# A change to a kernel

A Trainium2 kernel in raw Bass. Each change is traced through the code before it is run; then its result is given, and at the end why.

## The inputs

From the reference program:

~~~python
kernel_name = 'mk_adj_resnorm_d2_adj_r2_2051e1'
_drawn_inputs = setup_inputs
def setup_inputs(seed: int=0):
    np.random.seed(seed)
    _w = jnp.asarray
    def _rec_inputs():
        import jax
        import jax.numpy as jnp
        _gk = jax.random.key(seed)
        x = -0.000929 + 1 * jax.random.normal(jax.random.fold_in(_gk, 1), (8192, 64), jnp.float32)
        _a = jax.random.bernoulli(jax.random.fold_in(_gk, 2), 0.000976562, (8192, 8192))
        _a = jnp.logical_or(_a, jnp.swapaxes(_a, -1, -2))
        _a = jnp.logical_or(_a, jnp.eye(8192, dtype=bool))
        _af = _a.astype(jnp.float32)
        _af = _af * jax.random.uniform(jax.random.fold_in(_gk, 3), (8192, 8192), jnp.float32, 0.05, 0.0423436)
        adj = _af
        return (x, adj)
    x, adj = _rec_inputs()
    def _L0_gnn_setup():
        import jax, jax.numpy as jnp
        import numpy as np
        N, F_IN, F_OUT, K = (8192, 64, 64, 3)
        key = jax.random.key(seed)
        k1, k2, k3, k4 = jax.random.split(key, 4)
        x = jax.random.normal(k1, (N, F_IN), dtype=jnp.float32)
        L_tilde = jax.random.normal(k2, (N, N), dtype=jnp.float32) / np.float32(np.sqrt(N))
        stdv = 1.0 / np.sqrt(F_OUT)
        weights = jax.random.uniform(k3, (K + 1, F_IN, F_OUT), dtype=jnp.float32, minval=-stdv, maxval=stdv)
        bias = jax.random.uniform(k4, (F_OUT,), dtype=jnp.float32, minval=-stdv, maxval=stdv)
        return {'x': x, 'L_tilde': L_tilde, 'weights': weights, 'bias': bias}
    _L0_gnn_all = _L0_gnn_setup()
    _L0_gnn_in = {k: v for k, v in _L0_gnn_all.items() if k in ('weights', 'bias')}
    del _L0_gnn_all
    def _L1_gnn_setup():
        import jax, jax.numpy as jnp
        import numpy as np
        N = 5000
        DIM = 64
        F_CONST = 1.0
        B_CONST = 0.1
        R_CONST = 0.01
        key = jax.random.key(seed)
        k1, k2 = jax.random.split(key)
        t = jnp.zeros((1,), dtype=jnp.float32)
        x = jax.random.uniform(k1, (N, DIM), dtype=jnp.float32)
        A = jax.random.uniform(k2, (N, N), dtype=jnp.float32)
        return {'t': t, 'x': x, 'A': A}
    _L1_gnn_all = _L1_gnn_setup()
    _L1_gnn_in = {k: v for k, v in _L1_gnn_all.items() if k in ('t',)}
    del _L1_gnn_all
    return {'x': x, 'adj': adj, 'L0_gnn_weights': _L0_gnn_in['weights'], 'L0_gnn_bias': _L0_gnn_in['bias'], 'L1_gnn_t': _L1_gnn_in['t']}
def setup_inputs(seed=0):
    import zlib
    import numpy as np
    out = dict(_drawn_inputs(seed))
    spreads = {}
    factors = {}
    for name, (base, spread) in spreads.items():
        noise = np.random.default_rng([zlib.crc32(name.encode()), seed]).standard_normal(out[name].shape)
        drawn = base * np.exp(spread * noise) if base else spread * noise
        out[name] = jnp.asarray(drawn.astype(out[name].dtype))
    for name, factor in factors.items():
        out[name] = (out[name] * factor).astype(out[name].dtype)
    return out
~~~

## The kernel

This version passes the check below. Lines that stand in the diff are not repeated here, as marked.

~~~python
from contextlib import ExitStack
import concourse.bass as bass
from concourse import mybir
P = 128
ALU = mybir.AluOpType
F32 = mybir.dt.float32
F32R = mybir.dt.float32r
# ... lines 8 to 14 stand in the diff
NOW = (0, 1, 0, 1)
DIAGONAL = (DOWN, DOWN3)
class Row:
# ... lines 18 to 47 stand in the diff
    if isinstance(row.n, int) and row.n <= first:
        yield from range(max(1, row.n))
        return
    yield from range(first)
    with eng.Fori(first, row.n) as k:
        yield k
def at(k, position):
    return isinstance(k, int) and k == position
def column(row, k, nb):
    if row.sweep == DOWN:
        return (row.r + 1 + k) % nb
    if row.sweep == UP2:
        return (nb - 1) - k
    if row.sweep == DOWN3:
        return k
    return row.r + 1 + k
class Count:
    def __init__(self, eng, name, top, start=0):
        self.eng, self.top = eng, top
        self.reg = eng.alloc_register(name)
        eng.reg_mov(self.reg, start)
    def value(self):
        return self.eng.snap(self.reg, min_val=0, max_val=self.top)
    def add(self, by=1):
        self.eng.reg_add(self.reg, self.reg, by)
def chebyshev_program(nc: bass.Bass, a_blocks, x_rows, x_cols, weights, bias, out):
    nb, _, _, _, wide = a_blocks.shape
    tiles = wide // P
    half = tiles // 2
    feat = x_cols.shape[0]
    off_diagonal = nb * (nb - 1)
    assert feat == 64 and wide == 512 and (off_diagonal // 2) % SLOTS == 0
    many = 4 * nb * nb * tiles
    with ExitStack() as ctx:
        def sb(name, shape, dtype=F32):
            return ctx.enter_context(nc.sbuf_tensor(name, shape, dtype))
        def psum(name, shape):
            return ctx.enter_context(nc.psum_tensor(name, shape, F32))
        def sem(name):
            return ctx.enter_context(nc.semaphore(name))
        a_ring = sb("a_ring", [P, SLOTS, tiles * wide])
        a_diag = sb("a_diag", [P, 2, tiles * wide])
        a_high = sb("a_high", [P, 2, tiles * wide], F32R)
        a_low = sb("a_low", [P, 2, tiles * wide], F32R)
        operand = sb("operand", [P, nb, tiles, 2, 2, feat], F32R)
        staged = sb("staged", [P, tiles, 2, 2 * feat], F32R)
        cols = sb("cols", [P, nb, wide])
        natural = sb("natural", [P, nb, tiles, feat])
# ... lines 96 to 105 stand in the diff
        s_const = sem("s_const")
        s_ident = sem("s_ident")
        s_opinit = sem("s_opinit")
        s_slot = [sem(f"s_slot{i}") for i in range(SLOTS)]
        s_landed = sem("s_landed")
        s_diag = sem("s_diag")
        s_high = sem("s_high")
        s_low = sem("s_low")
        s_high_d = sem("s_high_d")
        s_low_d = sem("s_low_d")
        s_staged_a = sem("s_staged_a")
        s_staged_p = sem("s_staged_p")
        s_tile = sem("s_tile")
        s_zeroed = sem("s_zeroed")
        s_turnin = sem("s_turnin")
        s_turned = sem("s_turned")
        s_result = sem("s_result")
        s_bank = sem("s_bank")
# ... lines 124 to 129 stand in the diff
            quads = Count(sp, "quads", many)
            former = Count(sp, "former", many)
            row_at, col_at, edge = (sp.alloc_register(name) for name in ("row_at", "col_at", "edge"))
            sp.reg_mov(row_at, 0)
            sp.reg_mov(col_at, 1)
            def step(sweep):
                if sweep == DOWN:
                    sp.reg_add(col_at, col_at, 1)
                    sp.reg_alu(col_at, col_at, nb, op=ALU.mod)
                    sp.reg_alu(edge, col_at, row_at, op=ALU.is_equal)
                    sp.reg_add(row_at, row_at, edge)
                    sp.reg_add(col_at, col_at, edge)
                    sp.reg_add(col_at, col_at, edge)
                    sp.reg_alu(col_at, col_at, nb, op=ALU.mod)
                elif sweep == UP2:
                    sp.reg_alu(col_at, col_at, 1, op=ALU.subtract)
                    sp.reg_alu(edge, col_at, row_at, op=ALU.is_equal)
                    sp.reg_alu(row_at, row_at, edge, op=ALU.subtract)
                    sp.reg_alu(row_at, row_at, 0, op=ALU.max)
                    sp.reg_alu(edge, edge, nb, op=ALU.mult)
                    sp.reg_alu(col_at, col_at, edge, op=ALU.max)
                    sp.reg_alu(col_at, col_at, nb - 1, op=ALU.min)
                elif sweep == DOWN3:
                    sp.reg_add(col_at, col_at, 1)
                    sp.reg_alu(edge, col_at, row_at, op=ALU.is_equal)
                    sp.reg_add(row_at, row_at, edge)
                    sp.reg_alu(edge, edge, -nb, op=ALU.mult)
                    sp.reg_add(col_at, col_at, edge)
                    sp.reg_alu(col_at, col_at, 0, op=ALU.max)
                else:
                    sp.reg_add(col_at, col_at, 1)
                    sp.reg_alu(edge, col_at, nb, op=ALU.is_equal)
                    sp.reg_add(row_at, row_at, edge)
                    sp.reg_alu(col_at, col_at, nb, op=ALU.mod)
                    sp.reg_alu(edge, edge, row_at, op=ALU.mult)
                    sp.reg_add(col_at, col_at, edge)
                    sp.reg_alu(edge, edge, 1, op=ALU.min)
                    sp.reg_add(col_at, col_at, edge)
            def quad(sweep, first=False):
                q, f = quads.value(), former.value()
                for s in range(SLOTS):
                    if not first or s == SLOTS - 1:
                        oldest = (s + 1) % SLOTS
                        sp.wait_ge(s_slot[oldest], 16 * (q if oldest else q + 1))
                        sp.sem_inc(s_landed, 1)
                    if not first:
                        sp.wait_ge(s_low, f * (SLOTS * 2) + (s + 1) * 2)
                    r = sp.snap(row_at, min_val=0, max_val=nb - 1)
                    c = sp.snap(col_at, min_val=0, max_val=nb - 1)
                    sp.dma_start(a_ring[:, s, :],
                                 a_blocks[r, c].rearrange("p t i -> p (t i)")).then_inc(s_slot[s], 16)
                    step(sweep)
                quads.add()
                if not first:
                    former.add()
            quad(DOWN, first=True)
            with sp.Fori(1, off_diagonal // SLOTS) as _q:
                quad(DOWN)
            triangle = off_diagonal // 2 // SLOTS
            for sweep, start in ((UP2, (nb - 2, nb - 1)), (DOWN3, (1, 0)), (LAST, (0, 1))):
                sp.reg_mov(row_at, start[0])
                sp.reg_mov(col_at, start[1])
                with sp.Fori(0, triangle) as _q:
                    quad(sweep)
            for s in range(1, SLOTS):
                sp.wait_ge(s_slot[s], 16 * (off_diagonal // SLOTS + 3 * triangle))
                sp.sem_inc(s_landed, 1)
            sp.wait_ge(s_out, 16 * nb)
        @block.scalar
        def _(act):
            def load_diagonal(r, place):
                act.dma_start(a_diag[:, place, :], a_blocks[r, r].rearrange("p t i -> p (t i)")
                              ).then_inc(s_diag, 16)
            for c in range(4):
                part = slice(c * nb // 4, (c + 1) * nb // 4)
                act.dma_start(natural[:, part], x_rows[:, part]).then_inc(s_x[c], 16)
            act.dma_start(cols[feat:P], x_cols.rearrange("f (b i) -> f b i", i=wide)).then_inc(s_const, 16)
# ... lines 207 to 213 stand in the diff
            act.dma_start(turn_w[feat:P, 2, 0:feat], weights[2]).then_inc(s_const, 16)
            total = Count(act, "total", many)
            ring = Count(act, "ring", many)
            slot_no = Count(act, "slot_no", SLOTS - 1)
            diag = Count(act, "diag", many)
            loads = Count(act, "loads", many)
            closed = Count(act, "closed", many)
            norms = Count(act, "norms", many)
            freed = Count(act, "freed", many)
            tile_freed = Count(act, "tile_freed", many)
            col_at = act.alloc_register("col_at")
            handled = [0]
            def round_block(source, ready, done):
                high = a_high[:, total.value() % 2, :]
                for g in range(2):
                    if handled[0] >= 2:
                        act.wait_ge(s_tile, freed.value() + (g + 1) * half)
                    if g == 0:
                        act.wait_ge(*ready())
                    part = slice(g * half * wide, (g + 1) * half * wide)
# ... lines 234 to 247 stand in the diff
                handled[0] += 1
            def diagonal_block(first):
                if first:
                    loads.add()
# ... lines 252 to 274 stand in the diff
                        act.wait_ge(s_opinit, 1)
# ... lines 276 to 327 stand in the diff
            for row in rows(pool, nb):
                for k in blocks(pool, row):
                    if at(k, row.use_at) and row.before:
                        sweep, before = row.before
                        closed.add()
# ... lines 333 to 350 stand in the diff
            ring = Count(pe, "ring", many)
# ... lines 352 to 358 stand in the diff
                y = count.value()
                for t in range(tiles):
                    if t % half == 0:
                        pe.wait_ge(split, y * 2 + (t // half + 1))
                    pe.wait_ge(s_staged_a if t < half else s_staged_p, x * half + (t % half + 1))
# ... lines 364 to 381 stand in the diff
                bank, bank_before = number % 2, (number + 1) % 2
                if row.before:
                    pe.wait_ge(s_bank, banks.value())
                    banks.add()
                for k in blocks(pe, row):
# ... lines 387 to 398 stand in the diff
                row_no.add()
            turn(LAST, 4 * nb)
        @block.vector
        def _(dve):
            nc.vector.memset(operand[:, :, :, :, 1, :].bitcast(F32), 0.0)
            for c in range(4):
                part = slice(c * nb // 4, (c + 1) * nb // 4)
                dve.wait_ge(s_x[c], 16)
                nc.vector.tensor_copy(operand[:, part, :, 0, 0, :], natural[:, part])
                dve.drain()
                last = nc.vector.tensor_tensor(operand[:, part, :, 1, 0, :], natural[:, part],
                                               operand[:, part, :, 0, 0, :], ALU.subtract)
            last.then_inc(s_opinit, 1)
            dve.sem_inc(s_bank, 1)
            total = Count(dve, "total", many)
            ring = Count(dve, "ring", many)
            slot_no = Count(dve, "slot_no", SLOTS - 1)
            diag = Count(dve, "diag", many)
            loads = Count(dve, "loads", many)
            row_no = Count(dve, "row_no", many)
            norms = Count(dve, "norms", many)
            halves = (slice(0, feat), slice(feat, P))
            def split_block(source, count, ready, done):
                x, y = total.value(), count.value()
                for g in range(2):
                    part = slice(g * half * wide, (g + 1) * half * wide)
                    dve.wait_ge(ready, y * 2 + (g + 1))
                    nc.vector.tensor_tensor(a_low[:, x % 2, part], source[:, part],
# ... lines 427 to 451 stand in the diff
                mine, other = halves[now], halves[1 - now]
                if sweep in DIAGONAL:
                    nc.vector.tensor_copy(turn_in[other], cols[other, r])
# ... lines 455 to 460 stand in the diff
                    nc.vector.scalar_tensor_tensor(out=turn_in[mine], in0=acc[mine, bank], scalar=2.0,
                                                   in1=cols[mine, r], op0=ALU.mult, op1=ALU.add
                                                   ).then_inc(s_turnin, 1)
            def store_operand(r, side, value):
                nc.vector.tensor_copy(operand[:, r, :, 0, side, :], value)
# ... lines 466 to 504 stand in the diff
                if sweep in (DOWN, UP2):
                    nc.vector.scalar_tensor_tensor(out=cols[other, r], in0=acc[other, bank], scalar=2.0,
                                                   in1=cols[other, r], op0=ALU.mult, op1=ALU.subtract)
                    nc.vector.tensor_copy(cols[mine, r], turn_in[mine]).then_inc(s_bank, 1)
                elif sweep == DOWN3:
                    nc.vector.tensor_copy(cols[other, r], acc[other, bank]).then_inc(s_bank, 1)
                else:
                    dve.sem_inc(s_bank, 1)
            for row in rows(dve, nb):
                number = row_no.value()
                bank_before = (number + 1) % 2
                blocks_before = total.value()
                multiplied = blocks_before
                for k in blocks(dve, row):
                    if at(k, row.turn_at) and row.before:
                        sweep, before = row.before
                        dve.drain()
                        if sweep in (UP2, LAST) and at(before, nb - 1):
                            dve.wait_ge(s_zeroed, 1)
                        else:
                            dve.wait_ge(s_tile, blocks_before * tiles)
# ... lines 526 to 531 stand in the diff
                            nc.vector.tensor_copy(operand[:, row.r, :, :, 1, :],
                                                  zero[:].rearrange("p (t a f) -> p t a f", a=2, f=feat))
                            dve.drain()
                        store_result(sweep, before, number)
                        if sweep in DIAGONAL:
                            place = (loads.value() + 1) % 2
                            split_block(a_diag[:, place, :], diag, s_high_d, s_low_d)
                            multiplied = total.value()
                    if at(row.n, 0):
                        break
                    split_block(a_ring[:, slot_no.value(), :], ring, s_high, s_low)
                    slot_no.add()
                    dve.reg_alu(slot_no.reg, slot_no.reg, SLOTS, op=ALU.mod)
                if row.diagonal:
                    loads.add()
                    place = (loads.value() + 1) % 2
                    split_block(a_diag[:, place, :], diag, s_high_d, s_low_d)
                if row.before:
                    if row.before[0] in DIAGONAL:
                        dve.wait_ge(s_tile, multiplied * tiles)
                    keep_sums(*row.before, bank_before)
                row_no.add()
# ... lines 554 to 559 stand in the diff
    import concourse.bacc as bacc
    from concourse.bass_utils import run_bass_kernel_spmd
    n, feat = x.shape
    wide = 512
    nb, tiles = n // wide, wide // P
    adj, x = np.asarray(adj), np.asarray(x)
    a_blocks = np.ascontiguousarray(
        adj.reshape(nb, wide, nb, tiles, P).transpose(0, 2, 4, 3, 1))
    x_rows = np.ascontiguousarray(x.reshape(nb, tiles, P, feat).transpose(2, 0, 1, 3))
    arrays = {"a_blocks": a_blocks, "x_rows": x_rows, "x_cols": np.ascontiguousarray(x.T),
              "weights": np.ascontiguousarray(L0_gnn_weights), "bias": np.ascontiguousarray(L0_gnn_bias)}
    nc = bacc.Bacc("TRN2", target_bir_lowering=False, num_devices=1)
    args = [nc.dram_tensor(k, v.shape, F32, kind="ExternalInput").ap() for k, v in arrays.items()]
    out = nc.dram_tensor("out", (nb, P, tiles, feat), F32, kind="ExternalOutput").ap()
    chebyshev_program(nc, *args, out)
    result = run_bass_kernel_spmd(nc, [arrays], core_ids=[0])
    got = result.results[0]["out"]
    return np.ascontiguousarray(got.transpose(0, 2, 1, 3).reshape(n, feat))
~~~

## The check

Each version is built for the chip and then run in the instruction-level simulator with its race detector on. The run must end, and the outputs must be finite and agree with the reference within bounds. A version can fail by a data race, a semaphore race, a deadlock, NaN or inf, wrong values, a read of memory that it has not written, or a refusal by the build. The simulator fills memory that was never written with NaN and refuses most reads of bytes that still belong to an earlier tile.

## Change 1, to the kernel above

~~~diff
--- before.py
+++ after.py
@@ -8,7 +8,8 @@
 ACT = mybir.ActivationFunctionType
 AX_X = mybir.AxisListType.X
 SLOTS = 4
-CUT = 6
+CUT = (0, 6, 8, 9)
+TURN, USE = 2, (4, 4, 6, 7)
 EPS = 1e-5
 F_CONST, B_CONST, R_CONST = 1.0, 0.1, 0.01
 DOWN, UP2, DOWN3, LAST = range(4)
@@ -18,30 +19,31 @@
     def __init__(self, sweep, r, n, before):
         self.sweep, self.r, self.n, self.before = sweep, r, n, before
         self.diagonal = sweep in DIAGONAL
-        latest = max(0, (n if isinstance(n, int) else CUT) - 1)
-        self.turn_at = min(2, latest)
-        self.use_at = min(4, latest)
+        latest = max(0, (n if isinstance(n, int) else CUT[sweep]) - 1)
+        use = USE[before[0]] if before else 0
+        self.turn_at, self.use_at = min(TURN, latest), min(use, latest)
+        self.work_at = tuple(min(k, latest) for k in range(4, use))
 def rows(eng, nb):
     yield Row(DOWN, 0, nb - 1, None)
     with eng.Fori(1, nb) as r:
         yield Row(DOWN, r, nb - 1, (DOWN, r - 1))
     before = (DOWN, nb - 1)
-    for n in range(CUT):
+    for n in range(CUT[UP2]):
         yield Row(UP2, nb - 1 - n, n, before)
         before = (UP2, nb - 1 - n)
-    with eng.Fori(CUT, nb) as n:
+    with eng.Fori(CUT[UP2], nb) as n:
         yield Row(UP2, (nb - 1) - n, n, (UP2, nb - n))
     before = (UP2, 0)
-    for n in range(CUT):
+    for n in range(CUT[DOWN3]):
         yield Row(DOWN3, n, n, before)
         before = (DOWN3, n)
-    with eng.Fori(CUT, nb - 1) as n:
+    with eng.Fori(CUT[DOWN3], nb - 1) as n:
         yield Row(DOWN3, n, n, (DOWN3, n - 1))
     yield Row(DOWN3, nb - 1, nb - 1, (DOWN3, nb - 2))
     yield Row(LAST, 0, nb - 1, (DOWN3, nb - 1))
-    with eng.Fori(1, nb - CUT) as r:
+    with eng.Fori(1, nb - CUT[LAST]) as r:
         yield Row(LAST, r, (nb - 1) - r, (LAST, r - 1))
-    for n in range(CUT - 1, -1, -1):
+    for n in range(CUT[LAST] - 1, -1, -1):
         yield Row(LAST, nb - 1 - n, n, (LAST, nb - 2 - n))
 def blocks(eng, row):
     first = row.use_at + 1
@@ -96,10 +98,11 @@
         turn_in = sb("turn_in", [P, wide])
         zero = sb("zero", [P, wide])
         bias_all = sb("bias_all", [P, feat])
-        turn_w = sb("turn_w", [P, 3, P])
+        turn_w = sb("turn_w", [P, 4, P])
         h = sb("h", [P, tiles, feat])
         sq = sb("sq", [P, tiles, feat])
         stat = sb("stat", [P, 2, tiles])
+        eps = sb("eps", [P, 1])
         acc = psum("acc", [P, 2, wide])
         turned = psum("turned", [P, tiles, P])
         s_x = [sem(f"s_x{c}") for c in range(4)]
@@ -124,6 +127,12 @@
         s_var = sem("s_var")
         s_std = sem("s_std")
         s_out = sem("s_out")
+        def staging(sweep, col, t):
+            if sweep == LAST:
+                return (staged[:, t, 0].rearrange("p (a f) -> p a f", a=2),
+                        operand[:, col, t, :, NOW[LAST], :])
+            return (staged[:, t].rearrange("p a f -> p (a f)"),
+                    operand[:, col, t].rearrange("p a s f -> p (a s f)"))
         block = ctx.enter_context(nc.Block())
         @block.sync
         def _(sp):
@@ -207,7 +216,7 @@
             load_diagonal(0, 0)
             act.dma_start(bias_all[:, :], bias.rearrange("(a f) -> a f", a=1).broadcast_to([P, feat])
                           ).then_inc(s_const, 16)
-            act.wait_ge(s_ident, 3)
+            act.wait_ge(s_ident, 5)
             act.dma_start(turn_w[0:feat, 0, 0:feat], weights[1]).then_inc(s_const, 16)
             act.dma_start(turn_w[feat:P, 0, 0:feat], weights[0]).then_inc(s_const, 16)
             act.dma_start(turn_w[0:feat, 2, 0:feat], weights[3]).then_inc(s_const, 16)
@@ -234,14 +243,13 @@
                     act.activation(high[:, part], source[:, part], ACT.Copy).then_inc(done, 1)
                 if handled[0] >= 2:
                     freed.add(tiles)
-            def stage():
+            def stage(sweep):
                 col = act.snap(col_at, min_val=0, max_val=nb - 1)
                 for t in range(half):
                     if handled[0] >= 1:
                         act.wait_ge(s_tile, tile_freed.value() + (t + 1))
-                    act.activation(staged[:, t].rearrange("p a f -> p (a f)"),
-                                   operand[:, col, t].rearrange("p a s f -> p (a s f)"), ACT.Copy
-                                   ).then_inc(s_staged_a, 1)
+                    place, source = staging(sweep, col, t)
+                    act.activation(place, source, ACT.Copy).then_inc(s_staged_a, 1)
                 if handled[0] >= 1:
                     tile_freed.add(tiles)
                 total.add()
@@ -252,23 +260,25 @@
                 place = (loads.value() + 1) % 2
                 round_block(a_diag[:, place, :], lambda: (s_diag, 16 * loads.value()), s_high_d)
                 diag.add()
+            def deviation():
+                norms.add()
+                act.wait_ge(s_var, norms.value())
+                act.activation(stat[:, 1, :], stat[:, 1, :], ACT.Sqrt, scale=1.0 / feat, bias=eps[:, 0:1]
+                               ).then_inc(s_std, 1)
             for row in rows(act, nb):
                 for k in blocks(act, row):
                     if at(k, row.use_at) and row.before:
                         sweep, before = row.before
                         if sweep in (DOWN3, LAST):
-                            norms.add()
-                            act.wait_ge(s_var, norms.value())
-                            act.activation(stat[:, 1, :], stat[:, 1, :], ACT.Sqrt).then_inc(s_std, 1)
+                            deviation()
                         if sweep in DIAGONAL:
                             diagonal_block(first=False)
                             act.reg_mov(col_at, before)
                         closed.add()
-                        act.wait_ge(s_result, closed.value())
+                        if sweep != LAST:
+                            act.wait_ge(s_result, closed.value())
                         if sweep in DIAGONAL:
-                            stage()
-                        if sweep == LAST:
-                            act.dma_start(out[before], natural[:, before]).then_inc(s_out, 16)
+                            stage(sweep)
                     if at(row.n, 0):
                         break
                     if handled[0] == 0:
@@ -276,52 +286,55 @@
                     slot = slot_no.value()
                     round_block(a_ring[:, slot, :], lambda: (s_landed, ring.value() + 1), s_high)
                     act.reg_mov(col_at, column(row, k, nb))
-                    stage()
+                    stage(row.sweep)
                     ring.add()
                     slot_no.add()
                     act.reg_alu(slot_no.reg, slot_no.reg, SLOTS, op=ALU.mod)
+                if row.before and row.before[0] == LAST:
+                    act.wait_ge(s_result, closed.value())
+                    act.dma_start(out[row.before[1]], natural[:, row.before[1]]).then_inc(s_out, 16)
                 if row.diagonal:
                     split_before = diag.value()
                     diagonal_block(first=True)
                     act.reg_mov(col_at, row.r)
-                    stage()
+                    stage(row.sweep)
                     if not (row.sweep == DOWN3 and at(row.r, nb - 1)):
                         act.reg_mov(col_at, (row.r + 1) % nb)
                         if row.before:
                             act.wait_ge(s_low_d, split_before * 2)
                         load_diagonal(act.snap(col_at, min_val=0, max_val=nb - 1), loads.value() % 2)
-            norms.add()
-            act.wait_ge(s_var, norms.value())
-            act.activation(stat[:, 1, :], stat[:, 1, :], ACT.Sqrt).then_inc(s_std, 1)
+            deviation()
             closed.add()
             act.wait_ge(s_result, closed.value())
             act.dma_start(out[nb - 1], natural[:, nb - 1]).then_inc(s_out, 16)
         @block.gpsimd
         def _(pool):
             nc.gpsimd.memset(zero[:], 0.0)
+            nc.gpsimd.memset(eps[:], EPS)
             nc.gpsimd.memset(turn_w[:], 0.0).then_inc(s_ident, 1)
             pool.wait_ge(s_ident, 1)
-            nc.gpsimd.affine_select(out=turn_w[:, 0, feat:P], in_=turn_w[:, 0, feat:P],
-                                    compare_op=ALU.not_equal, fill=1.0, base=0,
-                                    pattern=[[-1, feat]], channel_multiplier=1).then_inc(s_ident, 1)
-            nc.gpsimd.affine_select(out=turn_w[:, 1, feat:P], in_=turn_w[:, 1, feat:P],
-                                    compare_op=ALU.not_equal, fill=1.0, base=-feat,
-                                    pattern=[[-1, feat]], channel_multiplier=1).then_inc(s_ident, 1)
+            for kind, sides in ((DOWN, (0,)), (UP2, (1,)), (LAST, (0, 1))):
+                for side in sides:
+                    rows_of_side = slice(side * feat, (side + 1) * feat)
+                    nc.gpsimd.affine_select(out=turn_w[rows_of_side, kind, feat:P],
+                                            in_=turn_w[rows_of_side, kind, feat:P],
+                                            compare_op=ALU.not_equal, fill=1.0, base=0,
+                                            pattern=[[-1, feat]], channel_multiplier=1).then_inc(s_ident, 1)
             closed = Count(pool, "closed", many)
             tile_freed = Count(pool, "tile_freed", many)
             col_at = pool.alloc_register("col_at")
             handled = [0]
+            pool.wait_ge(s_ident, 5)
             pool.wait_ge(s_opinit, 1)
             def wait_for_result():
                 pool.wait_ge(s_result, closed.value())
-            def stage():
+            def stage(sweep):
                 col = pool.snap(col_at, min_val=0, max_val=nb - 1)
                 for t in range(half, tiles):
                     if handled[0] >= 1:
                         pool.wait_ge(s_tile, tile_freed.value() + (t + 1))
-                    nc.gpsimd.tensor_copy(staged[:, t].rearrange("p a f -> p (a f)"),
-                                          operand[:, col, t].rearrange("p a s f -> p (a s f)")
-                                          ).then_inc(s_staged_p, 1)
+                    place, source = staging(sweep, col, t)
+                    nc.gpsimd.tensor_copy(place, source).then_inc(s_staged_p, 1)
                 if handled[0] >= 1:
                     tile_freed.add(tiles)
                 handled[0] += 1
@@ -333,18 +346,18 @@
                         if sweep in DIAGONAL:
                             pool.reg_mov(col_at, before)
                             wait_for_result()
-                            stage()
+                            stage(sweep)
                     if at(row.n, 0):
                         break
                     pool.reg_mov(col_at, column(row, k, nb))
                     if at(k, row.use_at) and row.before and row.before[0] not in DIAGONAL:
                         wait_for_result()
-                    stage()
+                    stage(row.sweep)
                 if row.diagonal:
                     pool.reg_mov(col_at, row.r)
                     if at(row.n, 0) and row.before:
                         wait_for_result()
-                    stage()
+                    stage(row.sweep)
         @block.tensor
         def _(pe):
             total = Count(pe, "total", many)
@@ -352,7 +365,7 @@
             diag = Count(pe, "diag", many)
             row_no = Count(pe, "row_no", many)
             banks = Count(pe, "banks", many, start=1)
-            def multiply(bank, start, on_diagonal=False):
+            def multiply(sweep, bank, start, on_diagonal=False):
                 x = total.value()
                 high, low = a_high[:, x % 2, :], a_low[:, x % 2, :]
                 count, split = (diag, s_low_d) if on_diagonal else (ring, s_low)
@@ -364,18 +377,19 @@
                     part = slice(t * wide, (t + 1) * wide)
                     nc.tensor.matmul(acc[:, bank, :], staged[:, t, 0, :], high[:, part],
                                      start=start and t == 0, stop=False, skip_group_check=True)
-                    nc.tensor.matmul(acc[:, bank, :], staged[:, t, 0, :], low[:, part],
-                                     start=False, stop=False, skip_group_check=True)
-                    nc.tensor.matmul(acc[:, bank, :], staged[:, t, 1, :], high[:, part],
-                                     start=False, stop=False, skip_group_check=True).then_inc(s_tile, 1)
+                    last = nc.tensor.matmul(acc[:, bank, :], staged[:, t, 0, :], low[:, part],
+                                            start=False, stop=False, skip_group_check=True)
+                    if sweep != LAST:
+                        last = nc.tensor.matmul(acc[:, bank, :], staged[:, t, 1, :], high[:, part],
+                                                start=False, stop=False, skip_group_check=True)
+                    last.then_inc(s_tile, 1)
                 total.add()
                 count.add()
             def turn(sweep, number):
                 pe.wait_ge(s_turnin, number)
-                kind = {DOWN: 0, UP2: 1, DOWN3: 2, LAST: 1}[sweep]
                 for t in range(tiles):
                     last = nc.tensor.matmul(turned[:, t, :], turn_in[:, t * P:(t + 1) * P],
-                                            turn_w[:, kind, :], start=True, stop=True)
+                                            turn_w[:, sweep, :], start=True, stop=True)
                 last.then_inc(s_turned, 1)
             for row in rows(pe, nb):
                 number = row_no.value()
@@ -387,12 +401,12 @@
                     if at(k, row.turn_at) and row.before:
                         turn(row.before[0], number)
                     if at(k, row.use_at) and row.before and row.before[0] in DIAGONAL:
-                        multiply(bank_before, False, on_diagonal=True)
+                        multiply(row.before[0], bank_before, False, on_diagonal=True)
                     if at(row.n, 0):
                         break
-                    multiply(bank, at(k, 0))
+                    multiply(row.sweep, bank, at(k, 0))
                 if row.diagonal:
-                    multiply(bank, at(row.n, 0), on_diagonal=True)
+                    multiply(row.sweep, bank, at(row.n, 0), on_diagonal=True)
                 elif at(row.n, 0):
                     nc.tensor.matmul(acc[:, bank, :], zero[:, 0:P], zero[:, :], start=True, stop=False,
                                      skip_group_check=True).then_inc(s_zeroed, 1)
@@ -427,25 +441,25 @@
                                             a_high[:, x % 2, part], ALU.subtract).then_inc(done, 1)
                 total.add()
                 count.add()
-            def layer_norm(dst, src):
-                mean, var = stat[:, 0, :], stat[:, 1, :]
-                nc.vector.tensor_reduce(out=mean, in_=src, op=ALU.add, axis=AX_X)
+            def center():
+                mean = stat[:, 0, :]
+                nc.vector.tensor_reduce(out=mean, in_=h[:], op=ALU.add, axis=AX_X)
                 dve.drain()
-                nc.vector.tensor_scalar(mean, mean, 1.0 / feat, None, ALU.mult)
+                nc.vector.scalar_tensor_tensor(out=h[:], in0=mean.unsqueeze(2).broadcast_to([P, tiles, feat]),
+                                               scalar=-1.0 / feat, in1=h[:], op0=ALU.mult, op1=ALU.add)
                 dve.drain()
-                nc.vector.tensor_tensor(src, src, mean.unsqueeze(2).broadcast_to([P, tiles, feat]),
-                                        ALU.subtract)
+            def square():
+                nc.vector.tensor_tensor(sq[:], h[:], h[:], ALU.mult)
                 dve.drain()
-                nc.vector.tensor_tensor(sq[:], src, src, ALU.mult)
+                nc.vector.tensor_reduce(out=stat[:, 1, :], in_=sq[:], op=ALU.add, axis=AX_X
+                                        ).then_inc(s_var, 1)
+                norms.add()
+            def normalise(r):
+                dve.wait_ge(s_std, norms.value())
+                nc.vector.reciprocal(stat[:, 0, :], stat[:, 1, :])
                 dve.drain()
-                nc.vector.tensor_reduce(out=var, in_=sq[:], op=ALU.add, axis=AX_X)
-                dve.drain()
-                nc.vector.tensor_scalar(var, var, 1.0 / feat, EPS, ALU.mult, ALU.add).then_inc(s_var, 1)
-                norms.add()
-                dve.wait_ge(s_std, norms.value())
-                nc.vector.reciprocal(var, var)
-                dve.drain()
-                return nc.vector.tensor_tensor(dst, src, var.unsqueeze(2).broadcast_to([P, tiles, feat]),
+                return nc.vector.tensor_tensor(natural[:, r], h[:],
+                                               stat[:, 0, :].unsqueeze(2).broadcast_to([P, tiles, feat]),
                                                ALU.mult)
             def gather_result(sweep, r, bank):
                 now = NOW[sweep]
@@ -455,6 +469,7 @@
                 if sweep == DOWN:
                     nc.vector.tensor_copy(turn_in[mine], acc[mine, bank]).then_inc(s_turnin, 1)
                 elif sweep == LAST:
+                    nc.vector.tensor_copy(turn_in[other], acc[other, bank])
                     nc.vector.tensor_tensor(turn_in[mine], acc[mine, bank], cols[mine, r], ALU.add
                                             ).then_inc(s_turnin, 1)
                 else:
@@ -466,39 +481,52 @@
                 dve.drain()
                 return nc.vector.tensor_tensor(operand[:, r, :, 1, side, :], value,
                                                operand[:, r, :, 0, side, :], ALU.subtract)
+            def work_on(step, sweep, r, number):
+                by_rows, share = turned[:, :, feat:P], turned[:, :, 0:feat]
+                if step == 0:
+                    dve.wait_ge(s_turned, number)
+                if sweep == DOWN3:
+                    if step == 0:
+                        nc.vector.tensor_tensor(h[:], natural[:, r], share, ALU.add)
+                        dve.drain()
+                        center()
+                    elif step == 1:
+                        square()
+                elif sweep == LAST:
+                    outer = stat[:, 0, :]
+                    if step == 0:
+                        nc.vector.tensor_tensor(sq[:], natural[:, r], by_rows, ALU.mult)
+                        nc.vector.tensor_scalar(h[:], natural[:, r], -B_CONST, F_CONST, ALU.mult, ALU.add)
+                        dve.drain()
+                        nc.vector.tensor_reduce(out=outer, in_=sq[:], op=ALU.add, axis=AX_X)
+                        dve.drain()
+                    elif step == 1:
+                        nc.vector.scalar_tensor_tensor(
+                            out=h[:], in0=outer.unsqueeze(2).broadcast_to([P, tiles, feat]),
+                            scalar=-R_CONST, in1=h[:], op0=ALU.mult, op1=ALU.add)
+                        dve.drain()
+                        nc.vector.tensor_tensor(h[:], h[:], natural[:, r], ALU.add)
+                        dve.drain()
+                    else:
+                        center()
+                        square()
             def store_result(sweep, r, number):
-                dve.wait_ge(s_turned, number)
                 side = 1 - NOW[sweep]
                 by_rows, share = turned[:, :, feat:P], turned[:, :, 0:feat]
-                if sweep == DOWN:
-                    nc.vector.tensor_tensor(natural[:, r], natural[:, r], share, ALU.add)
+                if sweep in (DOWN, UP2):
+                    dve.wait_ge(s_turned, number)
                     store_operand(r, side, by_rows).then_inc(s_result, 1)
-                elif sweep == UP2:
-                    store_operand(r, side, by_rows).then_inc(s_result, 1)
+                    if sweep == DOWN:
+                        nc.vector.tensor_tensor(natural[:, r], natural[:, r], share, ALU.add)
+                        dve.drain()
+                        nc.vector.tensor_tensor(natural[:, r], natural[:, r],
+                                                bias_all[:].unsqueeze(1).broadcast_to([P, tiles, feat]), ALU.add)
                 elif sweep == DOWN3:
-                    nc.vector.tensor_tensor(h[:], natural[:, r], share, ALU.add)
-                    dve.drain()
-                    nc.vector.tensor_tensor(h[:], h[:], bias_all[:].unsqueeze(1).broadcast_to([P, tiles, feat]),
-                                            ALU.add)
-                    dve.drain()
-                    layer_norm(natural[:, r], h[:])
+                    normalise(r)
                     dve.drain()
                     store_operand(r, side, natural[:, r]).then_inc(s_result, 1)
                 else:
-                    outer = stat[:, 0, :]
-                    nc.vector.tensor_tensor(sq[:], natural[:, r], by_rows, ALU.mult)
-                    nc.vector.tensor_scalar(h[:], natural[:, r], -B_CONST, F_CONST, ALU.mult, ALU.add)
-                    dve.drain()
-                    nc.vector.tensor_reduce(out=outer, in_=sq[:], op=ALU.add, axis=AX_X)
-                    dve.drain()
-                    nc.vector.tensor_scalar(outer, outer, R_CONST, None, ALU.mult)
-                    dve.drain()
-                    nc.vector.tensor_tensor(h[:], h[:], outer.unsqueeze(2).broadcast_to([P, tiles, feat]),
-                                            ALU.subtract)
-                    dve.drain()
-                    nc.vector.tensor_tensor(h[:], h[:], natural[:, r], ALU.add)
-                    dve.drain()
-                    layer_norm(natural[:, r], h[:]).then_inc(s_result, 1)
+                    normalise(r).then_inc(s_result, 1)
             def keep_sums(sweep, r, bank):
                 now = NOW[sweep]
                 mine, other = halves[now], halves[1 - now]
@@ -526,6 +554,9 @@
                         if sweep == DOWN:
                             dve.wait_ge(s_const, 6 * 16)
                         gather_result(sweep, before, bank_before)
+                    for step, position in enumerate(row.work_at):
+                        if at(k, position):
+                            work_on(step, *row.before, number)
                     if at(k, row.use_at) and row.before:
                         sweep, before = row.before
                         if row.sweep == DOWN3:
@@ -554,6 +585,8 @@
             dve.drain()
             dve.wait_ge(s_zeroed, 2)
             gather_result(LAST, nb - 1, (4 * nb + 1) % 2)
+            for step in range(3):
+                work_on(step, LAST, nb - 1, 4 * nb)
             store_result(LAST, nb - 1, 4 * nb)
 def kernel(x, adj, L0_gnn_weights, L0_gnn_bias, L1_gnn_t):
     import numpy as np
~~~

### Trace

1. The diff, in order.
- `CUT` and `USE` become per-sweep positions, and `TURN` is 2 for every sweep. `Row` gains `work_at`, and `rows` peels per sweep.
- `turn_w` grows from 3 to 4 kinds, `eps` is new, and `staging` picks the AP per sweep.
- Act: waits for `s_ident` 5, `stage(sweep)` is new, `deviation` uses scale and bias, and the LAST wait on `s_result` and the output DMA move to the row's end.
- Pool: `eps` memset, four affine selects, `s_ident` 5, `stage(sweep)`.
- PE: LAST drops the third matmul, and `turn` indexes `turn_w` by sweep.
- DVE: the layer norm is split into `center`, `square` and `normalise`. LAST gather fills `turn_in[other]`. `work_on` is new. The bias add moves to DOWN.

2. Do the rows still cover every n? nb = 8192/512 = 16. UP2: static n 0..5, loop 6..15. DOWN3: static 0..7, loop 8..14, then 15. LAST: row 0, loop r 1..6 (n 14..9), static n 8..0 for rows 7..15. Each sweep has 16 rows.

3. Do the fixed positions fit the loops? DOWN3 loop row: latest 7, `use_at` 6, `work_at` (4, 5), `blocks` gives 0..6, then `Fori(7, n)` with n at least 8. LAST loop row: latest 8, use 7, work (4, 5, 6), then `Fori(8, n)` with n at least 9. LAST n = 8 gives exactly range(8). LAST row 0 follows DOWN3, so use is 6 and work has two steps. At n = 1 all positions are 0, and DVE's code order is gather, work, store. Steps 0 and 1, or 0, 1 and 2, run once each.

4. Is an operand read before its later store? UP2 reads column r+1 at k = n-1. With n = 6 that is 5, after use 4. DOWN3 n = 7 reads column 6 at k = 6, where Act and Pool wait for `s_result` first. DOWN3 n = 8 reads column 7 at k = 7, after use 6. LAST row 0 reads column 15 at k = 14, after the store at 6. The order holds.

5. Can the shifted norm deadlock? In a DOWN3 middle row DVE runs step 1 (`square`, `s_var` +1) at k = 5 before splitting block 5. Act reaches `deviation` at k = 6 after rounding block 5, and DVE waits for `s_std` at k = 6 after splitting 5. Neither needs block 6. LAST shifts this by one. At n = 0, Act enters `deviation` before its `break`, while DVE needs only earlier tiles and PE's turn, which PE issues at k = 0. All rows proceed. `norms` rises once per row on both sides: 16 for DOWN3 and 16 for LAST, including the tail.

6. Act no longer waits for `s_result` at LAST's use position. What did that wait protect? LAST stores only `natural[:, r]`, never `operand`, and the output DMA now has its own `act.wait_ge(s_result, closed.value())` at the row end. `closed.add()` still precedes it in each row. Row 15 sends `out[14]`, and the tail sends 15. LAST row 0 has a DOWN3 predecessor and sends nothing. The total is 16 DMAs, matching `16 * nb`.

7. LAST staging. `operand[:, col, t, :, 1, :]` is [P, 2, 64] and the target is `staged[:, t, 0]` viewed as [P, 2, 64]. Accumulator partitions 0:64 receive the high part's product and 64:128 the low part's, each against `high` and `low` of A. Is the sum completed? Gather copies `acc[other]` to `turn_in[0:64]` and adds `cols[mine]` to `acc[64:128]`. Kind 3 has an identity for both sides, so `by_rows` sums the two halves. At row 15 the zero matmul covers 128 partitions, so both halves are defined.

8. At LAST row 0, k = 6, the DOWN3 diagonal intervenes. Act and Pool call `stage(sweep)` with DOWN3, and PE calls `multiply(row.before[0], ...)`, so three matmuls read both halves of `staged`. The LAST blocks around it use two matmuls. Each tile still gives one `s_tile` increment, on its last reader. The Trainium skill says matmuls complete in program order, so overwriting `staged` after that count is ordered.

9. `turn_w` indexing. DOWN needs an identity on side 0 and UP2 on side 1. DOWN3 reads only `share`, with weights 3 and 2 in kind 2. UP2 leaves old finite data in `turn_in[other]`, multiplied by zero rows. The new select on partitions 64:128 has base 0 where the old whole-tile form had base -64. These agree if the channel is counted from the operand's start. The Trainium skill does not say how this select counts; the change of base is consistent with a start-relative count, and nothing printed contradicts it. This remains a residual risk.

10. `s_ident`: 1 memset plus 1 + 1 + 2 selects = 5, and Act waits for all five. `eps` is written earlier on Pool, before the memset that increments. Act's first Sqrt comes long after its wait for 5, and Pool's select chain starts behind the memset. The bytes are written. `s_const` stays at six DMAs, 96.

11. DVE hazards. `center` drains after the mean and after updating `h`; `square` drains before its reduction. LAST step 0 drains before `outer` is used, and step 1 drains twice. Act rewrites `stat[:, 1]` only between `s_var` and `s_std`; DVE touches `stat[:, 0]` afterwards. `normalise` drains after the reciprocal, and DOWN3 drains before `store_operand`. DOWN's bias add follows a drain, and `s_const` was waited for in gather. Its next reader is DOWN3, many drains later.

12. Can PE overwrite `turned` while DVE still reads it? Work step 0 waits for `s_turned` and reads it. DOWN now reads `share` after `s_result` rises, but PE's next turn waits for the next `s_turnin`, which DVE raises in a later row after a drain. For `turn_in[other]`, the prior turn's `s_turned` was already awaited. LAST's bank release follows `s_std`, hence the gather reads. PE meanwhile writes the other bank, so no bank conflict arises.

13. Arithmetic. Sqrt gets sum/64 + eps. `center` adds -sum/64. LAST forms F - Bx - R·outer + x as before. Bias enters `natural` once per row in DOWN, before DOWN3 consumes it. Every `scalar_tensor_tensor` here has at most one PSUM input.

14. Space in bytes per partition: 65536 + 32768 + 3·16384 + 4096 + 32768 + 16384 + 2048 + 2048 + 256 + 2048 + 1024 + 1024 + 32 + 4 = 209188. The Trainium skill gives about 208 KiB usable, 212992. It fits, with small padding.

15. No fault was found. The riskiest new access is LAST's read of `acc[other, bank]` into `turn_in[other]`, closed by the `s_tile` or `s_zeroed` wait before gather and by `s_turned` of the preceding turn. The uncertain point is the channel base of the sliced select. The forecast is a pass.

Verdict before the run: it passes the check (chance of passing: 86 in 100).

### Result

The version failed with a data race.

~~~text
RaceCondition: Single-core race (core 0)
WRITE(a_high) without proper synchronization with prior op READ(a_high) which is PE instruction #9, but this WRITE is only synchronized with PE instructions through #6.
Prior Instruction I-18313 :  PE Matmult out=[dt.float32@acc_set:R[PE_tmp_18278][[1024, 128], [1, 512]]] in=[dt.float32r@a_high_set:R[PE_tmp_18307][[4096, 128], [1, 512]], dt.float32r@staged_set+640:[[1024, 128], [1, 128]]] start_tensor_calc=False stop_tensor_calc=False tile_size=(128, 128) tile_position=(0, 0)  update:S[s_tile]++1
Current Instruction I-767 : ACT Activation out=[dt.float32r@a_high_set:R[Activation_tmp_765][[4096, 128], [1, 1024]]] in=[dt.float32@a_ring_set:R[Activation_tmp_759][[8192, 128], [1, 1024]], 0, 1, 0] func=ActivationFunctionType.Copy  update:S[s_high]++1
~~~

## Trying a fix

The prior line is PE's third matmul for `t = 2` (`staged` offset 640 = 2·256 + 128), PE #9 at three matmuls per tile. The current line is Act's `a_high` rounding, ordered only through #6, the end of tile 1. Change 1's `if before else 0` gives the first DOWN row `use_at` 0, so `blocks` peels one block. The `Fori` body from k = 1 is therefore built with `handled[0]` at 1, and `if handled[0] >= 2` leaves out the `s_tile` wait for every iteration. Block 2 reuses half 0 of `a_high`; block 1's staging waited only for tiles 0 and 1, so rounding `g = 1` can overwrite tile 2. At least two blocks must be peeled. `USE[DOWN]` restores five and keeps `work_at` empty. Pool's `handled[0] >= 1` needs only one.

~~~diff
--- before.py
+++ after.py
@@ -21,5 +21,5 @@
         self.diagonal = sweep in DIAGONAL
         latest = max(0, (n if isinstance(n, int) else CUT[sweep]) - 1)
-        use = USE[before[0]] if before else 0
+        use = USE[before[0]] if before else USE[DOWN]
         self.turn_at, self.use_at = min(TURN, latest), min(use, latest)
         self.work_at = tuple(min(k, latest) for k in range(4, use))
~~~

With `use_at` 4 the first row peels blocks 0 to 4, as before the change. The loop body is then built with `handled[0]` at 5, so each rounding waits for `s_tile` and `freed` advances. `range(4, 4)` leaves `work_at` empty, and every other use of the position tests `row.before`. No count or space changes. What remains is a fault this early race hid, chiefly the select's base on partitions 64:128. Chance of passing: 86 in 100.

The patched version passed the check.

The run confirms the cause: with only the first row's position changed, the race is gone and no second fault shows. The patched version was not run on a chip. The patch cures the fault, since every rounding in the loop body now carries its `s_tile` wait. It gives up the first row's shorter peel, emitting five blocks where two suffice. The value of `first` in `blocks` is another place to mend.

## Why change 1 failed

The rule is in the code: the outcome of a guard decided while code is emitted must suit every trip of the body built under it. Before the change the first row's peel, set by `use_at`, also carried this guard past its threshold. A chip is exposed to the same race, since no wait orders Act's write of those bytes after PE's read of tile 2.

The trace in hindsight. Step 3 went wrong. It asked "Do the fixed positions fit the loops?" and tried only rows with a predecessor, although `if before else 0` stands in the diff. It was assumed that where `blocks` starts its loop matters only to the placement of work. Step 8 checked the reuse of `staged`, but no step followed the reuse of `a_high`.

The loss would also have lasted beyond the loop. At row 0's diagonal, block 15, the wait is emitted again, but `freed` is 0 where 13·4 = 52 is needed.

Step 9 left the channel base open. The patched version's outputs agree with the reference in the simulator, which bears out base 0 there. The byte total of step 14 recounts correctly at 209188.

To carry over. When a change alters how many iterations are peeled before a hardware loop, evaluate every build-time guard, such as `handled[0] >= 2`, at the moment the loop body is emitted, including for a first row without a predecessor.
